# A change to a kernel

A Trainium2 kernel in raw Bass. Each change is traced through the code before it is run; then its result is given, and at the end why.

## The inputs

The reference program's inputs, by name, type and shape:

~~~text
x: float32 [8, 112, 512]
ctx_2048: float32 [8, 375, 512]
L0_attn_W_K: float32 [16, 128, 512]
L0_attn_W_Q: float32 [16, 128, 512]
L0_attn_W_V: float32 [16, 128, 512]
L0_attn_W_O: float32 [512, 2048]
L0_xattn_Wq: float32 [512, 512]
L0_xattn_Wk: float32 [512, 512]
L0_xattn_Wv: float32 [512, 512]
L0_ffn_gate_w: float32 [8, 512]
L0_ffn_expert_gate: float32 [8, 352, 512]
L0_ffn_expert_up: float32 [8, 352, 512]
L0_ffn_expert_down: float32 [8, 512, 352]
L0_ffn_shared_gate: float32 [704, 512]
L0_ffn_shared_up: float32 [704, 512]
L0_ffn_shared_down: float32 [512, 704]
~~~

## The kernel

This version passes the check below. Parts that the changes do not touch are left out, as marked.

~~~python
from contextlib import ExitStack
import concourse.bass as bass
from concourse import mybir
F32 = mybir.dt.float32
F32R = mybir.dt.float32r
U32 = mybir.dt.uint32
ALU = mybir.AluOpType
ACT = mybir.ActivationFunctionType
X = mybir.AxisListType.X
NB, T, D, NT = 8, 112, 512, 896
HT = NT // 2
KC = 4
NH, DH = 16, 128
M, MC, MS = 375, 3, 125
XH = 16
VW = 34
NE, NI, NCH = 8, 352, 28
class Queue:
    def __init__(self, name, sem):
        self.name, self.sem, self.n, self.ops, self.met = name, sem, 0, [], {}
    def needs(self, *tokens):
        for t in tokens:
# ... lines 23 to 28 left out
            if self.met.get(key, 0) < value:
                self.met[key] = value
                self.ops.append(("wait", sem, value))
    def __call__(self, fn, *tokens, inc=True):
        self.needs(*tokens)
        if inc:
            self.n += 1
            self.ops.append(("do", fn, self.sem))
            return (self.name, self.sem, self.n)
        self.ops.append(("do", fn, None))
        return None
    def load(self, fn, lane, *tokens):
        self.needs(*tokens)
        lane[2] += 16
        self.ops.append(("dma", fn, lane[1]))
        return (lane[0], lane[1], lane[2])
    def last(self):
        return (self.name, self.sem, self.n) if self.n else None
# ... lines 47 to 56 left out
def decoder_layer(nc, x_d, ctx_d, wqk_d, wv_d, wo_d, wqx_d, wkv_d, gw_d, moe_d, ident_d, mask_d, iota_d, out_d):
    stack = ExitStack()
    with stack:
        place = [nc.sbuf_base + 63 & ~63]
        top = nc.sbuf_usable_end & ~31
        def sb(name, shape, dt):
            n = 4
            for s in shape[1:]:
                n *= s
            t = nc.alloc_sbuf_tensor_at(name, shape, dt, offset=place[0])
            place[0] += n + 31 & ~31
            assert place[0] <= top, (name, place[0], top)
            return t
        banks = [stack.enter_context(nc.psum_tensor(f"bank{i}", [128, 512], F32)) for i in range(8)]
        def queue(name):
            return Queue(name, stack.enter_context(nc.semaphore("q_" + name)))
        pe, act, dve, pool, sp = (queue(n) for n in ("pe", "act", "dve", "pool", "sp"))
        def lane(name):
            return [name, stack.enter_context(nc.semaphore("d_" + name)), 0]
        def mm(out, w, m, start, stop, *needs, inc=False):
            return pe(lambda e: e.matmul(out, w, m, start=start, stop=stop), *needs, inc=inc)
        def mm3(out, w, m, first, last, *needs, inc=False):
            mm(out, w[0], m[0], first, False, *needs)
            mm(out, w[1], m[0], False, False)
            return mm(out, w[0], m[1], False, last, inc=inc)
        def tr(out, in_, idn, *needs, inc=False):
            return pe(lambda e: e.transpose(out, in_, idn), *needs, inc=inc)
        def copy_act(out, in_, *needs):
            return act(lambda e: e.activation(out, in_, ACT.Copy), *needs)
        def copy_dve(out, in_, *needs):
            return dve(lambda e: e.tensor_copy(out, in_), *needs)
        def tt(q, out, a, b, op, *needs):
            return q(lambda e: e.tensor_tensor(out, a, b, op), *needs)
        def split(out, src, *needs, lo=None):
            th = copy_act(out[0], src, *needs)
            return tt(lo or dve, out[1], src, out[0].bitcast(F32), ALU.subtract, th)
        def pair(name, shape):
            return sb(name + "_hi", shape, F32R), sb(name + "_lo", shape, F32R)
        def at(p, *idx):
            return p[0].__getitem__(idx), p[1].__getitem__(idx)
        ident = sb("ident", [128, 128], F32)
        xs = sb("xs", [T, NB, D], F32)
        xT = pair("xT", [128, KC, NT])
# ... lines 100 to 106 left out
        base = place[0]
        act(lambda e: e.preload_act_table_set("natural_log_exp_and_others"), inc=False)
        def rsqrt_start(y, v, t, *free):
            t = act(lambda e: e.activation(y, v, ACT.Ln), t, *free)
            return act(lambda e: e.activation(y, y, ACT.Exp, scale=-0.5), t)
        def rsqrt_end(y, v, tmp, t, *free):
            t = dve(lambda e: e.scalar_tensor_tensor(tmp, y, -0.5, y, ALU.mult, ALU.mult), t, *free)
            t = tt(dve, tmp, tmp, v, ALU.mult, t)
            return dve(lambda e: e.scalar_tensor_tensor(y, tmp, 1.5, y, ALU.add, ALU.mult), t)
# ... lines 116 to 119 left out
        n_xn = [0]
        def ln_stats(rows, j, R, *needs):
            t = dve(lambda e: e.bn_stats(st[0:R, j, :], rows), *needs)
            t = dve(lambda e: e.bn_aggr(mv[0:R, j, :], st[0:R, j, :]), t)
            t = dve(lambda e: e.tensor_scalar(ve[0:R, j:j + 1], mv[0:R, j, 1:2], 1e-5, None, ALU.add), t)
            return rsqrt_start(rstd[0:R, j:j + 1], ve[0:R, j:j + 1], t)
        def ln_apply(rows, j, R, t_rstd, bank, free, x_free, at0):
            i, r = n_xn[0] % xn_use[0], n_rt[0] % 2
            n_xn[0] += 1
            n_rt[0] += 1
            t = rt_free[r] = rsqrt_end(rstd[0:R, j:j + 1], ve[0:R, j:j + 1], rt[r][0:R, 0:1], t_rstd, rt_free[r])
            t = dve(lambda e: e.tensor_scalar(xn[i][0:R, :], rows, mv[0:R, j, 0:1], rstd[0:R, j:j + 1],
                                              ALU.subtract, ALU.mult), t, xn_free[i])
            for k in range(KC):
                tp = tr(bank[:, k * R:(k + 1) * R], xn[i][0:R, k * 128:(k + 1) * 128], ident[0:R, 0:R],
                        t, t_id, free, inc=k == KC - 1)
            xn_free[i] = tp
            return split(at(xT, slice(None), slice(None), slice(at0, at0 + R)),
                         bank[:, 0:KC * R].rearrange("p (k t) -> p k t", k=KC), tp, x_free)
        NA = 7
        xa = sb("xa", [128, NA, D], F32)
        mask = sb("mask", [T, T], F32)
        xn.append(sb("xn1", [128, D], F32))
        wqk_f = [sb(f"wqk_f{i}", [128, KC, 256], F32) for i in range(2)]
        wqk = [pair(f"wqk{i}", [128, KC, 256]) for i in range(2)]
        wv_f = sb("wv_f", [128, KC, 256], F32)
        wv = pair("wv", [128, KC, 256])
        wo_f = sb("wo_f", [128, 2, D], F32)
        wo = pair("wo", [128, 2, D])
        qk = [sb(f"qk{i}", [128, 2, NT], F32) for i in range(2)]
        vv = [sb(f"vv{i}", [T, NB, 256], F32) for i in range(2)]
        sm = [sb(f"sm{i}", [T, 4, T], F32) for i in range(2)]
        pp = [sb(f"pp{i}", [T, 4, T], F32) for i in range(2)]
# ... lines 153 to 157 left out
        end_a = place[0]
        ctx = [pair(f"ctx{i}", [128, KC, MS]) for i in range(2)]
        start_p = place[0]
        assert start_p <= top - 32768
        place[0] = top - 32768
        wkv = pair("wkv", [128, KC, 2, D])
        l_x = [lane(f"x{i}") for i in range(NA)]
        l_c, l_m = lane("ident"), lane("mask")
        l_wqk = [lane("wqk0"), lane("wqk1")]
        l_wv, l_wo, l_wx = lane("wv"), lane("wo"), lane("wx")
        wqk_stage = [None, None]
        wv_stage = wo_stage = None
        PJ, SB_, TB = banks[0:4], banks[4:6], banks[6:8]
        pj_free, s_free, tb_free = [None] * 4, [None] * 2, [None] * 2
        n_pj = [0]
        def pj_next():
            i = n_pj[0] % 4
            n_pj[0] += 1
            return i
        ISQ = 1.0 / float(DH) ** 0.5
        def prep_wqk(h, free):
            i = h % 2
            t = sp.load(lambda e: e.dma_start(wqk_f[i][:, :, :], wqk_d[h]), l_wqk[i], wqk_stage[i])
            t = split(at(wqk[i], slice(None)), wqk_f[i][:, :, :], t, free, lo=pool)
            wqk_stage[i] = t
            return t
        def prep_wv(p, free):
            nonlocal wv_stage
            t = sp.load(lambda e: e.dma_start(wv_f[:, :, :], wv_d[p]), l_wv, wv_stage)
            wv_stage = split(at(wv, slice(None)), wv_f[:, :, :], t, free, lo=pool)
            return wv_stage
        def prep_wo(p, free):
            nonlocal wo_stage
            t = sp.load(lambda e: e.dma_start(wo_f[:, :, :], wo_d[p]), l_wo, wo_stage)
            wo_stage = split(at(wo, slice(None)), wo_f[:, :, :], t, free, lo=pool)
            return wo_stage
        t_wqk = [None] * NH
        t_pj = [None] * NH
# ... lines 196 to 198 left out
        for j in range(4):
            t_x.append(sp.load(lambda e, j=j: e.dma_start(xa[:, j, :], x_d[j]), l_x[j]))
            if j == 0:
                t_id = sp.load(lambda e: e.dma_start(ident[:, :], ident_d), l_c)
        t_xT = [None] * NA
        t_rs = {}
        def norm_first(j):
            tb_free[j % 2] = t_xT[j] = ln_apply(xa[:, j, :], j, 128, t_rs[j], TB[j % 2], tb_free[j % 2], None, 128 * j)
        t_wqk[0] = prep_wqk(0, None)
        for j in range(4, NA):
            t_x.append(sp.load(lambda e, j=j: e.dma_start(xa[:, j, :], x_d[j]), l_x[j]))
        t_wvp = prep_wv(0, None)
        for j in range(NA):
            t_rs[j] = ln_stats(xa[:, j, :], j, 128, t_x[j])
            if j >= 1:
                norm_first(j - 1)
# ... lines 215 to 234 left out
        t_v = [None] * (NH // 2)
        def project_v(p):
            t_done = []
            for b in range(0, NB, 2):
                i = pj_next()
                for c in range(2):
                    for k in range(KC):
                        t = mm3(PJ[i][0:T, c * 256:c * 256 + 256],
                                at(xT, slice(None), k, slice((b + c) * T, (b + c + 1) * T)),
                                at(wv, slice(None), k, slice(None)), k == 0, k == KC - 1,
                                t_wvp, t_xT, pj_free[i], inc=k == KC - 1)
                f = copy_act if b % 4 else copy_dve
                pj_free[i] = f(vv[p % 2][:, b:b + 2, :], PJ[i][0:T, :].rearrange("p (c n) -> p c n", c=2), t,
                               t_av[2 * p - 3] if p >= 2 else None)
                t_done.append(pj_free[i])
            t_v[p] = t_done
            return t
# ... lines 252 to 271 left out
        def normalise(h):
            for g in range(2):
                t = dve(lambda e, g=g: e.reciprocal(rc[g][:, :], rs[g][:, :]), t_sm[g])
                t_pn[g] = tt(dve, pp[g][:, :, :], pp[g][:, :, :],
                             rc[g][:, :].unsqueeze(2).to_broadcast([T, 4, T]), ALU.mult, t)
# ... lines 277 to 287 left out
        def weighted_v(h):
            nonlocal t_z
            o = (h % 2) * 128
            t_done = [t_z]
            for g in range(2):
                i = pj_next()
                for c in range(4):
                    t = mm(PJ[i][:, c * T:(c + 1) * T], vv[h // 2 % 2][:, 4 * g + c, o:o + 128],
                           pt[g][:, c * T:(c + 1) * T], True, True, t_pt[g], t_v[h // 2], pj_free[i], inc=c == 3)
                pj_free[i] = split(at(zT, slice(None), h % 2, slice(g * HT, g * HT + HT)), PJ[i][:, 0:HT], t, t_wo_pe)
            t_av[h] = t
            t_z = pj_free[i]
# ... lines 300 to 309 left out
        t_wkv = []
        def prep_wkv(k, stage):
            t = sp.load(lambda e: e.dma_start(wv_f[:, :, :].rearrange("p a n -> p (a n)"),
                                              wkv_d[:, k * 1024:(k + 1) * 1024]), l_wx, stage)
            t_wkv.append(split(at(wkv, slice(None), k), wv_f[:, :, :].rearrange("p (a b) n -> p a (b n)", a=2),
                               t, lo=pool))
        l_cx = [lane("cx0"), lane("cx1")]
        t_ctx = {}
# ... lines 318 to 321 left out
        for h in range(NH):
# ... lines 323 to 330 left out
            transpose_p(h)
            if h + 1 < NH:
                scores(h + 1)
            weighted_v(h)
            if h + 1 < NH:
                normalise(h + 1)
            if h == NH - 1:
                prep_wkv(3, t_wkv[-1])
                for m in range(2):
                    f = wo_f[:, :, :].rearrange("p a n -> p (a n)")[:, m * 512:m * 512 + 500]
                    t = sp.load(lambda e, f=f, m=m: e.dma_start(f, ctx_d[0, m].rearrange("p a n -> p (a n)")),
                                l_cx[m], wo_stage)
                    t_ctx[0, m] = split(at(ctx[m], slice(None)), f.rearrange("p (a n) -> p a n", a=KC), t, lo=pool)
            if h % 2:
                if h + 1 < NH:
                    t_vpe = project_v(h // 2 + 1)
                project_o(h // 2)
                if h + 1 < NH:
                    t_wop = prep_wo(h // 2 + 1, t_wo_pe)
        l_r = [lane(f"r{b}") for b in range(NB)]
        t_rows = []
        for b in range(NB):
# ... lines 353 to 360 left out
        done_a = [q.last() for q in (pe, act, dve, pool)]
        xn_use[0] = 1
        NU = 2 * NB
        place[0] = start_p
        def sbl(name, shape, dt):
            n = 4
            for s in shape[1:]:
                n *= s
            n = n + 31 & ~31
            for region in regions:
                if region[0] + n <= region[1]:
                    t = nc.alloc_sbuf_tensor_at(name, shape, dt, offset=region[0])
                    region[0] += n
                    return t
            raise AssertionError((name, regions))
        regions = [[base, base + NA * D * 4]]
        ep = []
        for i in range(4):
            ep.append((sbl(f"ep{i}_hi", [MS, 4 * T], F32R), sbl(f"ep{i}_lo", [MS, 4 * T], F32R)))
        regions = [[base + NA * D * 4, end_a], [start_p, top - 32768]]
        def pairl(name, shape):
            return sbl(name + "_hi", shape, F32R), sbl(name + "_lo", shape, F32R)
        kT = [sbl(f"kT{i}", [128, 8, M], F32R) for i in range(2)]
        qT = [sbl(f"qT{i}", [128, 8, 2, T], F32R) for i in range(2)]
        wqx = pairl("wqx", [128, KC, D])
        vb = [sbl(f"vb{i}", [MS, MC, XH, VW], F32R) for i in range(2)]
        kk = [sbl(f"kk{i}", [MS, XH, 4, 16], F32R) for i in range(2)]
        ctx += [pairl(f"ctx{i}", [128, KC, MS]) for i in (2, 3)]
        ctx_f = [sbl(f"ctx_f{i}", [128, KC, MS], F32) for i in range(2)]
        wx_f = sbl("wx_f", [128, 256], F32)
        ee = [sbl(f"ee{i}", [MS, 4 * T], F32) for i in range(2)]
        ep += [pairl(f"ep{i}", [MS, 4 * T]) for i in (4, 5)]
        oo = [sbl(f"oo{i}", [VW, 4 * T], F32) for i in range(2)]
        sq = [sbl(f"sq{i}", [MS, 256], F32) for i in range(2)]
        kn = [sbl(f"kn{i}", [MS, 256], F32) for i in range(2)]
        ss = [sbl(f"ss{i}", [MS, XH], F32) for i in range(2)]
        rr = [sbl(f"rr{i}", [MS, XH], F32) for i in range(2)]
        rq = [sbl(f"rq{i}", [MS, XH], F32) for i in range(2)]
        zz = sbl("zz", [T, 4, 16], F32)
        zc = sbl("zc", [T, 4], F32)
        gw_f = sbl("gw_f", [128, KC, NE], F32)
        gw = pairl("gw", [128, KC, NE])
# ... lines 403 to 405 left out
        ix8 = sbl("ix8", [T, 8], U32)
        ixf = sbl("ixf", [T, 8], F32)
        w2 = sbl("w2", [T, 2], F32)
        cm0 = sbl("cm0", [T, NE], F32)
        cm1 = sbl("cm1", [T, NE], F32)
        comb = sbl("comb", [T, NB, NE], F32)
        iot = sbl("iot", [T, NE], F32)
        t_wqx = []
        t = None
        for k in range(2 * KC):
            t = sp.load(lambda e, k=k: e.dma_start(wx_f[:, :], wqx_d[:, k * 256:(k + 1) * 256]), l_wx, done_a, t)
            t = split(at(wqx, slice(None), k // 2, slice(k % 2 * 256, k % 2 * 256 + 256)), wx_f[:, :], t, done_a, lo=pool)
        t_wqx = t
        t_one = None
        for i in range(2):
            pool(lambda e, i=i: e.memset(vb[i][:, :, :, 32:33].bitcast(F32), 1.0), done_a)
            t_one = pool(lambda e, i=i: e.memset(vb[i][:, :, :, 33:34].bitcast(F32), 0.0), done_a)
        t_zero = [dve(lambda e, i=i: e.memset(qT[i][:, :, :, :].bitcast(F32), 0.0), done_a) for i in range(2)]
        KB, SX, AB, TX = banks[0:2], banks[2:5], banks[5], banks[6:8]
        kb_free, sx_free, tx_free = pj_free[0:2], [pj_free[2], pj_free[3], s_free[0]], list(tb_free)
        ab_free = s_free[1]
        n_kb, n_sx, n_tx, n_ep = [0], [0], [0], [0]
        def turn(c, n):
            i = c[0] % n
            c[0] += 1
            return i
        ctx_stage = [done_a, done_a]
        ctx_use = [None, None, done_a, done_a]
        def load_ctx(b, m):
            n = b * MC + m
            if b >= NB:
                return
            i, j = n % 2, n % 4
            t = sp.load(lambda e: e.dma_start(ctx_f[i][:, :, :], ctx_d[b, m]), l_cx[i], ctx_stage[i])
            ctx_stage[i] = t_ctx[b, m] = split(at(ctx[j], slice(None)), ctx_f[i][:, :, :], t, ctx_use[j], lo=pool)
        vb_free, kT_free, qT_free = [done_a] * 2, [done_a] * 2, [done_a] * 2
        sq_free, kn_free, kk_free = [done_a] * 2, [done_a] * 2, [done_a] * 2
        t_kT, t_qT, t_vb = [None] * NU, [None] * NU, [None] * NU
        rows = {}
        n_row = [0]
        def rms(i, src, R, t):
            t_sq = t = act(lambda e: e.activation(sq[i][0:R, :], src, ACT.Square), t, sq_free[i])
            t = dve(lambda e: e.tensor_reduce(ss[i][0:R, :], sq[i][0:R, :].rearrange("p (h d) -> p h d", d=16),
                                              X, ALU.add), t, kn_free[i])
            sq_free[i] = t
            return t_sq, dve(lambda e: e.tensor_scalar(ss[i][0:R, :], ss[i][0:R, :], 1.0 / 16, 1e-6, ALU.mult, ALU.add), t)
        def kv_rows(u, m):
            if u >= NU:
                return
            b, hf = u // 2, u % 2
            j = (b * MC + m) % 4
            i = turn(n_kb, 2)
            for k in range(KC):
                t = mm3(KB[i][0:MS, :], at(ctx[j], slice(None), k, slice(None)),
                        at(wkv, slice(None), k, hf, slice(None)), k == 0, k == KC - 1,
                        t_ctx[b, m], t_wkv, kb_free[i], inc=k == KC - 1)
            ctx_use[j] = t
            r = turn(n_row, 2)
            src = KB[i][0:MS, 0:256]
            t_sq, t_r = rms(r, src, MS, t)
            v = KB[i][0:MS, 256:512].rearrange("p (h d) -> p h d", d=16)
            vh, vl = vb[u % 2][:, m, :, 0:16], vb[u % 2][:, m, :, 16:32]
            t = copy_act(vh, v, t, vb_free[u % 2], t_one)
            t_r = rsqrt_start(rr[r][0:MS, :], ss[r][0:MS, :], t_r)
            t_vb[u] = tt(dve, vl, v, vh.bitcast(F32), ALU.subtract, t, vb_free[u % 2])
            rows[u, m] = (i, r, src, MS, [t_sq, t_r, t_vb[u]])
            if hf and m < 2:
                load_ctx(b + 1, m + 1)
            if hf and m == 2:
                load_ctx(b + 2, 0)
        def q_rows(u):
            if u >= NU:
                return
            b, hf = u // 2, u % 2
            i = turn(n_kb, 2)
            for k in range(KC):
                t = mm3(KB[i][0:T, 0:256], at(xT, slice(None), k, slice(b * T, (b + 1) * T)),
                        at(wqx, slice(None), k, slice(hf * 256, hf * 256 + 256)), k == 0, k == KC - 1,
                        t_xT2[b], t_wqx, kb_free[i], inc=k == KC - 1)
            t_q_pe[b] = t
            r = turn(n_row, 2)
            t_sq, t_r = rms(r, KB[i][0:T, 0:256], T, t)
            t_r = rsqrt_start(rr[r][0:T, :], ss[r][0:T, :], t_r)
            rows[u, "q"] = (i, r, KB[i][0:T, 0:256], T, [t_sq, t_r])
        def finish_rows(u, m):
            if u >= NU:
                return
            i, r, src, R, t = rows.pop((u, m))
            t = rsqrt_end(rr[r][0:R, :], ss[r][0:R, :], rq[r][0:R, :], t)
            t = tt(dve, kn[r][0:R, :].rearrange("p (h d) -> p h d", d=16), src.rearrange("p (h d) -> p h d", d=16),
                   rr[r][0:R, :].unsqueeze(2).to_broadcast([R, XH, 16]), ALU.mult, t, kn_free[r])
            kb_free[i] = t
            row = kn[r][0:R, :].rearrange("p (h d) -> p h d", d=16)
            twice = row.unsqueeze(2).to_broadcast([R, XH, 2, 16])
            o = kk[r][0:R, :, :, :]
            if m == "q":
                hi, lo, first = o[:, :, 0:2, :], o[:, :, 2:4, :], o[:, :, 0, :]
            else:
                o = o.rearrange("p h (a c) d -> p h a c d", c=2)
                hi, lo, first = o[:, :, :, 0, :], o[:, :, :, 1, :], kk[r][0:R, :, 0, :]
            t = copy_dve(hi, twice, t, kk_free[r])
            first2 = first.bitcast(F32).unsqueeze(2).to_broadcast([R, XH, 2, 16])
            t = tt(dve, lo, twice, first2, ALU.subtract, t)
            kn_free[r] = t
            rows[u, m] = (r, R, t)
        def turn_rows(u, m):
            if u >= NU:
                return
            r, R, t = rows.pop((u, m))
            s = kk[r][0:R, :, :, :].bitcast(F32).rearrange("p (g h) a d -> p g (h a d)", h=2)
            for c in range(2):
                i = turn(n_tx, 2)
                for g in range(4):
                    tp = tr(TX[i][:, g * R:(g + 1) * R], s[:, 4 * c + g, :], ident[0:R, 0:R], t, tx_free[i], inc=g == 3)
                src = TX[i][:, 0:4 * R].rearrange("p (g t) -> p g t", g=4)
                if m == "q":
                    for o in range(2):
                        tx_free[i] = copy_act(qT[u % 2][64 * o:64 * o + 64, 4 * c:4 * c + 4, o, :],
                                              src[64 * o:64 * o + 64], tp, qT_free[u % 2], t_zero)
                    t_qT[u] = tx_free[i]
                else:
                    tx_free[i] = copy_act(kT[u % 2][:, 4 * c:4 * c + 4, m * MS:(m + 1) * MS], src, tp, kT_free[u % 2])
                    t_kT[u] = tx_free[i]
            kk_free[r] = tp
        ee_free, ep_free = [done_a] * 2, [done_a + t_rows] * 6
        oo_free = [done_a] * 2
        probs = {}
        outs = {}
        n_ee = [0]
        n_oo = [0]
        def score_quad(u, q):
            if u >= NU:
                return
            for m in range(MC):
                i = turn(n_sx, 3)
                for c in range(2):
                    t = mm(SX[i][0:MS, c * 2 * T:(c + 1) * 2 * T], kT[u % 2][:, 2 * q + c, m * MS:(m + 1) * MS],
                           qT[u % 2][:, 2 * q + c, :, :], True, True, t_kT[u], t_qT[u], sx_free[i], inc=c == 1)
                if m == MC - 1 and q == 3:
                    kT_free[u % 2] = qT_free[u % 2] = t
                e, p = turn(n_ee, 2), turn(n_ep, 6)
                t = act(lambda en, e=e, i=i: en.activation(ee[e][:, :], SX[i][0:MS, 0:4 * T], ACT.Exp, scale=0.25),
                        t, ee_free[e])
                sx_free[i] = t
                t = copy_dve(ep[p][0][:, :], ee[e][:, :], t, ep_free[p])
                t = tt(pool if m in LO_POOL else dve, ep[p][1][:, :], ee[e][:, :], ep[p][0][:, :].bitcast(F32),
                       ALU.subtract, t, ep_free[p])
                ee_free[e] = t
                probs[u, q, m] = (p, t)
        LO_POOL = (1,)
        def value_quad(u, q):
            nonlocal ab_free
            for c in range(4):
                for m in range(MC):
                    p, t = probs[u, q, m]
                    w = vb[u % 2][:, m, 4 * q + c, :]
                    o = AB[0:VW, c * T:(c + 1) * T]
                    mm(o, w, ep[p][0][:, c * T:(c + 1) * T], m == 0, False, t, t_vb[u], t_one, ab_free)
                    t = mm(o, w, ep[p][1][:, c * T:(c + 1) * T], False, m == MC - 1, inc=c == 3)
                    if c == 3:
                        ep_free[p] = t
            if q == 3:
                vb_free[u % 2] = t
            i = turn(n_oo, 2)
            ab_free = copy_act(oo[i][:, :], AB[0:VW, 0:4 * T], t, oo_free[i])
            outs[u, q] = (i, ab_free)
        t_zz = done_a
        t_row2 = list(t_rows)
        def out_quad(u, q):
            nonlocal t_zz
            b, hf = u // 2, u % 2
            i, t = outs.pop((u, q))
            j = turn(n_tx, 2)
            for c in range(4):
                tp = tr(TX[j][0:T, c * VW:(c + 1) * VW], oo[i][:, c * T:(c + 1) * T], ident[0:VW, 0:VW], t,
                        tx_free[j], inc=c == 3)
            oo_free[i] = tp
            o = TX[j][0:T, 0:4 * VW].rearrange("p (c w) -> p c w", w=VW)
            t0 = dve(lambda e: e.reciprocal(zc[:, :], o[:, :, 32]), tp, t_zz)
            t1 = dve(lambda e: e.tensor_reduce(zz[:, :, :], o[:, :, 0:32].rearrange("p c (a d) -> p c d a", a=2),
                                               X, ALU.add), tp, t_zz)
            tx_free[j] = t1
            t = tt(dve, zz[:, :, :], zz[:, :, :], zc[:, :].unsqueeze(2).to_broadcast([T, 4, 16]), ALU.mult, t0, t1)
            n = (hf * XH + 4 * q) * 16
            t_zz = t_row2[b] = tt(dve, xs[:, b, n:n + 64].rearrange("p (c d) -> p c d", d=16),
                                  xs[:, b, n:n + 64].rearrange("p (c d) -> p c d", d=16), zz[:, :, :], ALU.add,
                                  t, t_row2[b], t_ln[b])
        t_ln = [None] * NB
        t_xT2, t_xT3, t_comb = [None] * NB, [None] * NB, [None] * NB
        t_q_pe = [None] * NB
        t_rt = done_a
        t_n2, t_n3 = {}, {}
        def second_norm(b, part):
            if b >= NB:
                return
            if part == 0:
                t_n2[b] = ln_stats(xs[:, b, :], b, T, t_rows[b], t_xa)
            else:
                j = turn(n_tx, 2)
                tx_free[j] = t_xT2[b] = ln_apply(xs[:, b, :], b, T, t_n2[b], TX[j], tx_free[j], done_a, b * T)
                t_ln[b] = t_xT2[b]
        def third_norm(b, part):
            if b < 0:
                return
            if part == 0:
                t_n3[b] = ln_stats(xs[:, b, :], b, T, t_row2[b])
            else:
                j = turn(n_tx, 2)
                tx_free[j] = t_xT3[b] = ln_apply(xs[:, b, :], b, T, t_n3[b], TX[j], tx_free[j], t_q_pe[b], b * T)
        t_xa = t_xT[NA - 1]
        load_ctx(0, 2)
        load_ctx(1, 0)
        kv_rows(0, 0)
        second_norm(0, 0)
        finish_rows(0, 0)
        kv_rows(0, 1)
        second_norm(0, 1)
        turn_rows(0, 0)
        finish_rows(0, 1)
        kv_rows(0, 2)
        turn_rows(0, 1)
        finish_rows(0, 2)
        q_rows(0)
        turn_rows(0, 2)
        finish_rows(0, "q")
        kv_rows(1, 0)
        turn_rows(0, "q")
        finish_rows(1, 0)
        score_quad(0, 0)
        t = sp.load(lambda e: e.dma_start(gw_f[:, :, :], gw_d), l_wx, t_wqx)
        t_iot = sp.load(lambda e: e.dma_start(iot[:, :], iota_d), l_wx)
        t_gw = split(at(gw, slice(None)), gw_f[:, :, :], t_iot, done_a, lo=pool)
        for u in range(NU):
            n = u + 1
            b, hf = u // 2, u % 2
            score_quad(u, 1)
            q_rows(n)
            turn_rows(n, 0)
            value_quad(u, 0)
            finish_rows(n, "q")
            score_quad(u, 2)
            kv_rows(n, 1)
            value_quad(u, 1)
            out_quad(u, 0)
            if hf == 0:
                third_norm(b - 1, 0)
            finish_rows(n, 1)
            turn_rows(n, "q")
            score_quad(u, 3)
            kv_rows(n, 2)
            value_quad(u, 2)
            out_quad(u, 1)
            if hf == 0:
                second_norm(b + 1, 0)
            finish_rows(n, 2)
            turn_rows(n, 1)
            value_quad(u, 3)
            out_quad(u, 2)
            if hf == 0:
                third_norm(b - 1, 1)
                second_norm(b + 1, 1)
            turn_rows(n, 2)
            kv_rows(n + 1, 0)
            out_quad(u, 3)
            score_quad(n, 0)
            finish_rows(n + 1, 0)
        third_norm(NB - 1, 0)
        third_norm(NB - 1, 1)
        def route(b):
            nonlocal t_rt
            i = turn(n_kb, 2)
            for k in range(KC):
                t = mm3(KB[i][0:T, 0:NE], at(xT, slice(None), k, slice(b * T, (b + 1) * T)),
                        at(gw, slice(None), k, slice(None)), k == 0, k == KC - 1, t_xT3[b], t_gw, kb_free[i],
                        inc=k == KC - 1)
            l = KB[i][0:T, 0:NE]
            t = dve(lambda e: e.tensor_reduce(r1[:, 0:1], l, X, ALU.max, negate=True), t, t_rt)
            t = act(lambda e: e.activation(pr[:, :], l, ACT.Exp, bias=r1[:, 0:1], accum_out=r1[:, 1:2]), t)
            kb_free[i] = t
            t = dve(lambda e: e.reciprocal(r1[:, 2:3], r1[:, 1:2]), t)
            t = dve(lambda e: e.tensor_scalar(pr[:, :], pr[:, :], r1[:, 2:3], None, ALU.mult), t)
            t = dve(lambda e: e.max(mx8[:, :], pr[:, :]), t)
            t0 = dve(lambda e: e.max_index(ix8[:, :], mx8[:, :], pr[:, :]), t)
            t0 = copy_dve(ixf[:, :], ix8[:, :], t0)
            t = tt(dve, r1[:, 3:4], mx8[:, 0:1], mx8[:, 1:2], ALU.add, t)
            t = dve(lambda e: e.tensor_scalar(r1[:, 3:4], r1[:, 3:4], 1e-20, None, ALU.add), t)
            t = dve(lambda e: e.reciprocal(r1[:, 3:4], r1[:, 3:4]), t)
            t = dve(lambda e: e.tensor_scalar(w2[:, :], mx8[:, 0:2], r1[:, 3:4], None, ALU.mult), t)
            ta = dve(lambda e: e.tensor_scalar(cm0[:, :], iot[:, :], ixf[:, 0:1], w2[:, 0:1], ALU.is_equal, ALU.mult),
                     t, t0, t_iot)
            tb = dve(lambda e: e.tensor_scalar(cm1[:, :], iot[:, :], ixf[:, 1:2], w2[:, 1:2], ALU.is_equal, ALU.mult),
                     t, t0)
            t_rt = t_comb[b] = tt(dve, comb[:, b, :], cm0[:, :], cm1[:, :], ALU.add, ta, tb)
# ... lines 699 to 701 left out
        place[0] = base
# ... lines 703 to 710 left out
        AC, GU = banks[0:4], banks[4:8]
# ... lines 712 to 792 left out
def kernel(x, ctx_2048, L0_attn_W_K, L0_attn_W_Q, L0_attn_W_V, L0_attn_W_O, L0_xattn_Wq, L0_xattn_Wk, L0_xattn_Wv,
# ... lines 794 to 798 left out
    def c(a):
        return np.ascontiguousarray(a)
    def inner(a):
        a = np.asarray(a)
        a = np.swapaxes(a, -1, -2)
        a = a.reshape(a.shape[:-2] + (KC, 128, a.shape[-1]))
        return np.swapaxes(a, -2, -3)
    wk, wq, wv = (np.asarray(a) for a in (L0_attn_W_K, L0_attn_W_Q, L0_attn_W_V))
    wqk = inner(np.concatenate([wq, wk], axis=1))
    wvp = inner(wv.reshape(NH // 2, 2 * DH, D))
    wo = np.asarray(L0_attn_W_O).T.reshape(NH // 2, 2, DH, D).transpose(0, 2, 1, 3)
    ctx = inner(np.asarray(ctx_2048).reshape(NB, MC, MS, D))
    wcat = np.concatenate([np.asarray(L0_xattn_Wk), np.asarray(L0_xattn_Wv)], axis=0)
    wcat = wcat.reshape(2, XH, 16, 2, D).transpose(0, 3, 1, 2, 4).reshape(2 * 512, D)
    wkv = inner(wcat).reshape(128, KC * 1024)
    wqx = inner(L0_xattn_Wq).reshape(128, KC * D)
    gw = inner(L0_ffn_gate_w)
# ... lines 816 to 826 left out
    arrays = {
# ... lines 828 to 830 left out
        "iota": np.tile(np.arange(NE, dtype=np.float32), (T, 1)),
    }
    nc = bacc.Bacc("TRN2", target_bir_lowering=False, num_devices=1)
    args = [nc.dram_tensor(k, a.shape, mybir.dt.from_np(a.dtype), kind="ExternalInput").ap() for k, a in arrays.items()]
    out = nc.dram_tensor("out", (NB, T, D), F32, kind="ExternalOutput").ap()
# ... lines 836 to 839 left out
~~~

## The check

Each version is built for the chip and then run in the instruction-level simulator with its race detector on. The run must end, and the outputs must be finite and agree with the reference within bounds. A version can fail by a data race, a semaphore race, a deadlock, NaN or inf, wrong values, a read of memory that it has not written, or a refusal by the build. The simulator fills memory that was never written with NaN and refuses most reads of bytes that still belong to an earlier tile.

## Change 1, to the kernel above

~~~diff
--- before.py
+++ after.py
@@ -134,14 +134,21 @@
                 tp = tr(bank[:, k * R:(k + 1) * R], xn[i][0:R, k * 128:(k + 1) * 128], ident[0:R, 0:R],
                         t, t_id, free, inc=k == KC - 1)
             xn_free[i] = tp
-            return split(at(xT, slice(None), slice(None), slice(at0, at0 + R)),
-                         bank[:, 0:KC * R].rearrange("p (k t) -> p k t", k=KC), tp, x_free)
+            to = at(xT, slice(None), slice(None), slice(at0, at0 + R))
+            src = bank[:, 0:KC * R].rearrange("p (k t) -> p k t", k=KC)
+            return to, src, copy_act(to[0], src, tp, x_free)
+        def ln_rest(to, src, t):
+            return tt(dve, to[1], src, to[0].bitcast(F32), ALU.subtract, t)
         NA = 7
         xa = sb("xa", [128, NA, D], F32)
         mask = sb("mask", [T, T], F32)
         xn.append(sb("xn1", [128, D], F32))
+        place_f = place[0]
         wqk_f = [sb(f"wqk_f{i}", [128, KC, 256], F32) for i in range(2)]
+        wqx_f = nc.alloc_sbuf_tensor_at("wqx_f", [128, KC, D], F32, offset=place_f)
+        place_w = place[0]
         wqk = [pair(f"wqk{i}", [128, KC, 256]) for i in range(2)]
+        wqx = [nc.alloc_sbuf_tensor_at(f"wqx{i}", [128, KC, D], F32R, offset=place_w + i * KC * D * 4) for i in range(2)]
         wv_f = sb("wv_f", [128, KC, 256], F32)
         wv = pair("wv", [128, KC, 256])
         wo_f = sb("wo_f", [128, 2, D], F32)
@@ -164,7 +171,7 @@
         l_x = [lane(f"x{i}") for i in range(NA)]
         l_c, l_m = lane("ident"), lane("mask")
         l_wqk = [lane("wqk0"), lane("wqk1")]
-        l_wv, l_wo, l_wx = lane("wv"), lane("wo"), lane("wx")
+        l_wv, l_wo, l_wx, l_wq, l_g = (lane(n) for n in ("wv", "wo", "wx", "wq", "g"))
         wqk_stage = [None, None]
         wv_stage = wo_stage = None
         PJ, SB_, TB = banks[0:4], banks[4:6], banks[6:8]
@@ -203,7 +210,8 @@
         t_xT = [None] * NA
         t_rs = {}
         def norm_first(j):
-            tb_free[j % 2] = t_xT[j] = ln_apply(xa[:, j, :], j, 128, t_rs[j], TB[j % 2], tb_free[j % 2], None, 128 * j)
+            tb_free[j % 2] = t_xT[j] = ln_rest(*ln_apply(xa[:, j, :], j, 128, t_rs[j], TB[j % 2], tb_free[j % 2],
+                                                        None, 128 * j))
         t_wqk[0] = prep_wqk(0, None)
         for j in range(4, NA):
             t_x.append(sp.load(lambda e, j=j: e.dma_start(xa[:, j, :], x_d[j]), l_x[j]))
@@ -334,6 +342,8 @@
             weighted_v(h)
             if h + 1 < NH:
                 normalise(h + 1)
+            if h == NH - 2:
+                t_wqx = sp.load(lambda e: e.dma_start(wqx_f[:, :, :].rearrange("p a n -> p (a n)"), wqx_d), l_wq, wqk_stage)
             if h == NH - 1:
                 prep_wkv(3, t_wkv[-1])
                 for m in range(2):
@@ -341,6 +351,7 @@
                     t = sp.load(lambda e, f=f, m=m: e.dma_start(f, ctx_d[0, m].rearrange("p a n -> p (a n)")),
                                 l_cx[m], wo_stage)
                     t_ctx[0, m] = split(at(ctx[m], slice(None)), f.rearrange("p (a n) -> p a n", a=KC), t, lo=pool)
+                t_wqx = split([w[:, :, :] for w in wqx], wqx_f[:, :, :], t_wqx, t_pj[NH - 1], lo=pool)
             if h % 2:
                 if h + 1 < NH:
                     t_vpe = project_v(h // 2 + 1)
@@ -377,21 +388,18 @@
         ep = []
         for i in range(4):
             ep.append((sbl(f"ep{i}_hi", [MS, 4 * T], F32R), sbl(f"ep{i}_lo", [MS, 4 * T], F32R)))
-        regions = [[base + NA * D * 4, end_a], [start_p, top - 32768]]
+        regions = [[base + NA * D * 4, place_f], [place_w + 2 * KC * D * 4, end_a], [place_f, place_w], [start_p, top - 32768]]
         def pairl(name, shape):
             return sbl(name + "_hi", shape, F32R), sbl(name + "_lo", shape, F32R)
         kT = [sbl(f"kT{i}", [128, 8, M], F32R) for i in range(2)]
         qT = [sbl(f"qT{i}", [128, 8, 2, T], F32R) for i in range(2)]
-        wqx = pairl("wqx", [128, KC, D])
         vb = [sbl(f"vb{i}", [MS, MC, XH, VW], F32R) for i in range(2)]
         kk = [sbl(f"kk{i}", [MS, XH, 4, 16], F32R) for i in range(2)]
         ctx += [pairl(f"ctx{i}", [128, KC, MS]) for i in (2, 3)]
         ctx_f = [sbl(f"ctx_f{i}", [128, KC, MS], F32) for i in range(2)]
-        wx_f = sbl("wx_f", [128, 256], F32)
-        ee = [sbl(f"ee{i}", [MS, 4 * T], F32) for i in range(2)]
+        ee = [sbl(f"ee{i}", [MS, 4 * T], F32) for i in range(3)]
         ep += [pairl(f"ep{i}", [MS, 4 * T]) for i in (4, 5)]
         oo = [sbl(f"oo{i}", [VW, 4 * T], F32) for i in range(2)]
-        sq = [sbl(f"sq{i}", [MS, 256], F32) for i in range(2)]
         kn = [sbl(f"kn{i}", [MS, 256], F32) for i in range(2)]
         ss = [sbl(f"ss{i}", [MS, XH], F32) for i in range(2)]
         rr = [sbl(f"rr{i}", [MS, XH], F32) for i in range(2)]
@@ -410,12 +418,6 @@
         cm1 = sbl("cm1", [T, NE], F32)
         comb = sbl("comb", [T, NB, NE], F32)
         iot = sbl("iot", [T, NE], F32)
-        t_wqx = []
-        t = None
-        for k in range(2 * KC):
-            t = sp.load(lambda e, k=k: e.dma_start(wx_f[:, :], wqx_d[:, k * 256:(k + 1) * 256]), l_wx, done_a, t)
-            t = split(at(wqx, slice(None), k // 2, slice(k % 2 * 256, k % 2 * 256 + 256)), wx_f[:, :], t, done_a, lo=pool)
-        t_wqx = t
         t_one = None
         for i in range(2):
             pool(lambda e, i=i: e.memset(vb[i][:, :, :, 32:33].bitcast(F32), 1.0), done_a)
@@ -439,86 +441,78 @@
             t = sp.load(lambda e: e.dma_start(ctx_f[i][:, :, :], ctx_d[b, m]), l_cx[i], ctx_stage[i])
             ctx_stage[i] = t_ctx[b, m] = split(at(ctx[j], slice(None)), ctx_f[i][:, :, :], t, ctx_use[j], lo=pool)
         vb_free, kT_free, qT_free = [done_a] * 2, [done_a] * 2, [done_a] * 2
-        sq_free, kn_free, kk_free = [done_a] * 2, [done_a] * 2, [done_a] * 2
+        kn_free, kk_free = [done_a] * 2, [done_a] * 2
         t_kT, t_qT, t_vb = [None] * NU, [None] * NU, [None] * NU
         rows = {}
         n_row = [0]
-        def rms(i, src, R, t):
-            t_sq = t = act(lambda e: e.activation(sq[i][0:R, :], src, ACT.Square), t, sq_free[i])
-            t = dve(lambda e: e.tensor_reduce(ss[i][0:R, :], sq[i][0:R, :].rearrange("p (h d) -> p h d", d=16),
-                                              X, ALU.add), t, kn_free[i])
-            sq_free[i] = t
-            return t_sq, dve(lambda e: e.tensor_scalar(ss[i][0:R, :], ss[i][0:R, :], 1.0 / 16, 1e-6, ALU.mult, ALU.add), t)
-        def kv_rows(u, m):
-            if u >= NU:
-                return
+        kx = "q"
+        def rows_pe(u, m):
             b, hf = u // 2, u % 2
-            j = (b * MC + m) % 4
-            i = turn(n_kb, 2)
-            for k in range(KC):
-                t = mm3(KB[i][0:MS, :], at(ctx[j], slice(None), k, slice(None)),
-                        at(wkv, slice(None), k, hf, slice(None)), k == 0, k == KC - 1,
-                        t_ctx[b, m], t_wkv, kb_free[i], inc=k == KC - 1)
-            ctx_use[j] = t
-            r = turn(n_row, 2)
-            src = KB[i][0:MS, 0:256]
-            t_sq, t_r = rms(r, src, MS, t)
-            v = KB[i][0:MS, 256:512].rearrange("p (h d) -> p h d", d=16)
-            vh, vl = vb[u % 2][:, m, :, 0:16], vb[u % 2][:, m, :, 16:32]
-            t = copy_act(vh, v, t, vb_free[u % 2], t_one)
-            t_r = rsqrt_start(rr[r][0:MS, :], ss[r][0:MS, :], t_r)
-            t_vb[u] = tt(dve, vl, v, vh.bitcast(F32), ALU.subtract, t, vb_free[u % 2])
-            rows[u, m] = (i, r, src, MS, [t_sq, t_r, t_vb[u]])
-            if hf and m < 2:
-                load_ctx(b + 1, m + 1)
-            if hf and m == 2:
-                load_ctx(b + 2, 0)
-        def q_rows(u):
-            if u >= NU:
-                return
-            b, hf = u // 2, u % 2
-            i = turn(n_kb, 2)
-            for k in range(KC):
-                t = mm3(KB[i][0:T, 0:256], at(xT, slice(None), k, slice(b * T, (b + 1) * T)),
-                        at(wqx, slice(None), k, slice(hf * 256, hf * 256 + 256)), k == 0, k == KC - 1,
-                        t_xT2[b], t_wqx, kb_free[i], inc=k == KC - 1)
-            t_q_pe[b] = t
-            r = turn(n_row, 2)
-            t_sq, t_r = rms(r, KB[i][0:T, 0:256], T, t)
-            t_r = rsqrt_start(rr[r][0:T, :], ss[r][0:T, :], t_r)
-            rows[u, "q"] = (i, r, KB[i][0:T, 0:256], T, [t_sq, t_r])
-        def finish_rows(u, m):
-            if u >= NU:
-                return
-            i, r, src, R, t = rows.pop((u, m))
+            i, r = turn(n_kb, 2), turn(n_row, 2)
+            if m == kx:
+                for k in range(KC):
+                    t = mm3(KB[i][0:T, 0:256], at(xT, slice(None), k, slice(b * T, (b + 1) * T)),
+                            at(wqx, slice(None), k, slice(hf * 256, hf * 256 + 256)), k == 0, k == KC - 1,
+                            t_xT2[b], t_wqx, kb_free[i], inc=k == KC - 1)
+                t_q_pe[b] = t
+                rows[u, m] = [i, r, T, t]
+            else:
+                j = (b * MC + m) % 4
+                for k in range(KC):
+                    t = mm3(KB[i][0:MS, :], at(ctx[j], slice(None), k, slice(None)),
+                            at(wkv, slice(None), k, hf, slice(None)), k == 0, k == KC - 1,
+                            t_ctx[b, m], t_wkv, kb_free[i], inc=k == KC - 1)
+                ctx_use[j] = t
+                rows[u, m] = [i, r, MS, t]
+        def rows_square(u, m):
+            i, r, R, t = rows[u, m]
+            src = KB[i][0:R, 0:256]
+            t_s = act(lambda e: e.activation(kn[r][0:R, :], src, ACT.Square), t, kn_free[r])
+            t_v = t_s
+            if m != kx:
+                t_v = copy_act(vb[u % 2][:, m, :, 0:16], KB[i][0:MS, 256:512].rearrange("p (h d) -> p h d", d=16), t,
+                               vb_free[u % 2], t_one)
+            rows[u, m] += [t_s, t_v]
+        def rows_sum(u, m):
+            i, r, R, t, t_s, t_v = rows[u, m]
+            t = dve(lambda e: e.tensor_reduce(ss[r][0:R, :], kn[r][0:R, :].rearrange("p (h d) -> p h d", d=16),
+                                              X, ALU.add), t_s, kn_free[r])
+            rows[u, m][3] = dve(lambda e: e.tensor_scalar(ss[r][0:R, :], ss[r][0:R, :], 1.0 / 16, 1e-6, ALU.mult,
+                                                          ALU.add), t)
+            if m != kx:
+                vh, vl = vb[u % 2][:, m, :, 0:16], vb[u % 2][:, m, :, 16:32]
+                t_vb[u] = tt(dve, vl, KB[i][0:MS, 256:512].rearrange("p (h d) -> p h d", d=16), vh.bitcast(F32),
+                             ALU.subtract, t_v, vb_free[u % 2])
+        def rows_root(u, m):
+            i, r, R, t = rows[u, m][0:4]
+            rows[u, m][3] = rsqrt_start(rr[r][0:R, :], ss[r][0:R, :], t)
+        def rows_finish(u, m):
+            i, r, R, t, t_s, t_v = rows[u, m]
             t = rsqrt_end(rr[r][0:R, :], ss[r][0:R, :], rq[r][0:R, :], t)
-            t = tt(dve, kn[r][0:R, :].rearrange("p (h d) -> p h d", d=16), src.rearrange("p (h d) -> p h d", d=16),
-                   rr[r][0:R, :].unsqueeze(2).to_broadcast([R, XH, 16]), ALU.mult, t, kn_free[r])
+            t = tt(dve, kn[r][0:R, :].rearrange("p (h d) -> p h d", d=16),
+                   KB[i][0:R, 0:256].rearrange("p (h d) -> p h d", d=16),
+                   rr[r][0:R, :].unsqueeze(2).to_broadcast([R, XH, 16]), ALU.mult, t, t_s, t_v, kn_free[r])
             kb_free[i] = t
             row = kn[r][0:R, :].rearrange("p (h d) -> p h d", d=16)
             twice = row.unsqueeze(2).to_broadcast([R, XH, 2, 16])
             o = kk[r][0:R, :, :, :]
-            if m == "q":
+            if m == kx:
                 hi, lo, first = o[:, :, 0:2, :], o[:, :, 2:4, :], o[:, :, 0, :]
             else:
                 o = o.rearrange("p h (a c) d -> p h a c d", c=2)
                 hi, lo, first = o[:, :, :, 0, :], o[:, :, :, 1, :], kk[r][0:R, :, 0, :]
             t = copy_dve(hi, twice, t, kk_free[r])
             first2 = first.bitcast(F32).unsqueeze(2).to_broadcast([R, XH, 2, 16])
-            t = tt(dve, lo, twice, first2, ALU.subtract, t)
-            kn_free[r] = t
-            rows[u, m] = (r, R, t)
-        def turn_rows(u, m):
-            if u >= NU:
-                return
-            r, R, t = rows.pop((u, m))
+            kn_free[r] = rows[u, m][3] = tt(dve, lo, twice, first2, ALU.subtract, t)
+        def rows_turn(u, m):
+            i, r, R, t = rows.pop((u, m))[0:4]
             s = kk[r][0:R, :, :, :].bitcast(F32).rearrange("p (g h) a d -> p g (h a d)", h=2)
             for c in range(2):
                 i = turn(n_tx, 2)
                 for g in range(4):
                     tp = tr(TX[i][:, g * R:(g + 1) * R], s[:, 4 * c + g, :], ident[0:R, 0:R], t, tx_free[i], inc=g == 3)
                 src = TX[i][:, 0:4 * R].rearrange("p (g t) -> p g t", g=4)
-                if m == "q":
+                if m == kx:
                     for o in range(2):
                         tx_free[i] = copy_act(qT[u % 2][64 * o:64 * o + 64, 4 * c:4 * c + 4, o, :],
                                               src[64 * o:64 * o + 64], tp, qT_free[u % 2], t_zero)
@@ -527,15 +521,14 @@
                     tx_free[i] = copy_act(kT[u % 2][:, 4 * c:4 * c + 4, m * MS:(m + 1) * MS], src, tp, kT_free[u % 2])
                     t_kT[u] = tx_free[i]
             kk_free[r] = tp
-        ee_free, ep_free = [done_a] * 2, [done_a + t_rows] * 6
+        ee_free, ep_free = [done_a] * 3, [done_a + t_rows] * 6
         oo_free = [done_a] * 2
         probs = {}
         outs = {}
         n_ee = [0]
         n_oo = [0]
-        def score_quad(u, q):
-            if u >= NU:
-                return
+        LO_POOL = (0, 1)
+        def score_pe(u, q):
             for m in range(MC):
                 i = turn(n_sx, 3)
                 for c in range(2):
@@ -543,17 +536,21 @@
                            qT[u % 2][:, 2 * q + c, :, :], True, True, t_kT[u], t_qT[u], sx_free[i], inc=c == 1)
                 if m == MC - 1 and q == 3:
                     kT_free[u % 2] = qT_free[u % 2] = t
-                e, p = turn(n_ee, 2), turn(n_ep, 6)
+                e = turn(n_ee, 3)
                 t = act(lambda en, e=e, i=i: en.activation(ee[e][:, :], SX[i][0:MS, 0:4 * T], ACT.Exp, scale=0.25),
                         t, ee_free[e])
                 sx_free[i] = t
+                probs[u, q, m] = (e, t)
+        def score_split(u, q):
+            for m in range(MC):
+                e, t = probs[u, q, m]
+                p = turn(n_ep, 6)
                 t = copy_dve(ep[p][0][:, :], ee[e][:, :], t, ep_free[p])
                 t = tt(pool if m in LO_POOL else dve, ep[p][1][:, :], ee[e][:, :], ep[p][0][:, :].bitcast(F32),
                        ALU.subtract, t, ep_free[p])
                 ee_free[e] = t
                 probs[u, q, m] = (p, t)
-        LO_POOL = (1,)
-        def value_quad(u, q):
+        def value_pe(u, q):
             nonlocal ab_free
             for c in range(4):
                 for m in range(MC):
@@ -571,15 +568,18 @@
             outs[u, q] = (i, ab_free)
         t_zz = done_a
         t_row2 = list(t_rows)
-        def out_quad(u, q):
-            nonlocal t_zz
-            b, hf = u // 2, u % 2
+        def out_pe(u, q):
             i, t = outs.pop((u, q))
             j = turn(n_tx, 2)
             for c in range(4):
                 tp = tr(TX[j][0:T, c * VW:(c + 1) * VW], oo[i][:, c * T:(c + 1) * T], ident[0:VW, 0:VW], t,
                         tx_free[j], inc=c == 3)
             oo_free[i] = tp
+            outs[u, q] = (j, tp)
+        def out_add(u, q):
+            nonlocal t_zz
+            b, hf = u // 2, u % 2
+            j, tp = outs.pop((u, q))
             o = TX[j][0:T, 0:4 * VW].rearrange("p (c w) -> p c w", w=VW)
             t0 = dve(lambda e: e.reciprocal(zc[:, :], o[:, :, 32]), tp, t_zz)
             t1 = dve(lambda e: e.tensor_reduce(zz[:, :, :], o[:, :, 0:32].rearrange("p c (a d) -> p c d a", a=2),
@@ -596,81 +596,83 @@
         t_rt = done_a
         t_n2, t_n3 = {}, {}
         def second_norm(b, part):
-            if b >= NB:
-                return
             if part == 0:
                 t_n2[b] = ln_stats(xs[:, b, :], b, T, t_rows[b], t_xa)
+            elif part == 1:
+                j = turn(n_tx, 2)
+                t_n2[b] = (j,) + ln_apply(xs[:, b, :], b, T, t_n2[b], TX[j], tx_free[j], done_a, b * T)
             else:
-                j = turn(n_tx, 2)
-                tx_free[j] = t_xT2[b] = ln_apply(xs[:, b, :], b, T, t_n2[b], TX[j], tx_free[j], done_a, b * T)
-                t_ln[b] = t_xT2[b]
+                j, *rest = t_n2[b]
+                tx_free[j] = t_xT2[b] = t_ln[b] = ln_rest(*rest)
         def third_norm(b, part):
-            if b < 0:
-                return
             if part == 0:
                 t_n3[b] = ln_stats(xs[:, b, :], b, T, t_row2[b])
+            elif part == 1:
+                j = turn(n_tx, 2)
+                t_n3[b] = (j,) + ln_apply(xs[:, b, :], b, T, t_n3[b], TX[j], tx_free[j], t_q_pe[b], b * T)
             else:
-                j = turn(n_tx, 2)
-                tx_free[j] = t_xT3[b] = ln_apply(xs[:, b, :], b, T, t_n3[b], TX[j], tx_free[j], t_q_pe[b], b * T)
+                j, *rest = t_n3[b]
+                tx_free[j] = t_xT3[b] = ln_rest(*rest)
+        def step(new, mid, old, quad, nxt, prev, norm):
+            if prev:
+                out_add(*prev)
+            if old:
+                rows_turn(*old)
+            if mid:
+                rows_sum(*mid)
+                rows_root(*mid)
+            if quad:
+                value_pe(*quad)
+            if nxt:
+                score_pe(*nxt)
+            if mid:
+                rows_finish(*mid)
+            if nxt:
+                score_split(*nxt)
+            if norm:
+                norm[0](*norm[1:])
+            if new:
+                rows_pe(*new)
+                rows_square(*new)
+                u, m = new
+                if u % 2 and m in (0, 1):
+                    load_ctx(u // 2 + 1, m + 1)
+                if u % 2 and m == 2:
+                    load_ctx(u // 2 + 2, 0)
+            if quad:
+                out_pe(*quad)
+            if norm:
+                if norm[2] == 1:
+                    norm[0](norm[1], 2)
         t_xa = t_xT[NA - 1]
         load_ctx(0, 2)
         load_ctx(1, 0)
-        kv_rows(0, 0)
+        t_iot = sp.load(lambda e: e.dma_start(gw_f[:, :, :], gw_d), l_g, done_a)
+        t_iot = sp.load(lambda e: e.dma_start(iot[:, :], iota_d), l_g, done_a)
+        t_gw = split(at(gw, slice(None)), gw_f[:, :, :], t_iot, done_a, lo=pool)
+        items = [(0, 0), (0, 1), (0, 2), (0, kx)]
+        items += [(u, m) for u in range(1, NU) for m in (kx, 0, 1, 2)] + [None] * 8
+        quads = [(u, q) for u in range(NU) for q in range(4)] + [None]
+        norms = {}
+        for b in range(1, NB):
+            norms[2 * b - 2, 0] = (second_norm, b, 0)
+            norms[2 * b - 2, 1] = (second_norm, b, 1)
+            norms[2 * b, 2] = (third_norm, b - 1, 0)
+            norms[2 * b, 3] = (third_norm, b - 1, 1)
         second_norm(0, 0)
-        finish_rows(0, 0)
-        kv_rows(0, 1)
         second_norm(0, 1)
-        turn_rows(0, 0)
-        finish_rows(0, 1)
-        kv_rows(0, 2)
-        turn_rows(0, 1)
-        finish_rows(0, 2)
-        q_rows(0)
-        turn_rows(0, 2)
-        finish_rows(0, "q")
-        kv_rows(1, 0)
-        turn_rows(0, "q")
-        finish_rows(1, 0)
-        score_quad(0, 0)
-        t = sp.load(lambda e: e.dma_start(gw_f[:, :, :], gw_d), l_wx, t_wqx)
-        t_iot = sp.load(lambda e: e.dma_start(iot[:, :], iota_d), l_wx)
-        t_gw = split(at(gw, slice(None)), gw_f[:, :, :], t_iot, done_a, lo=pool)
-        for u in range(NU):
-            n = u + 1
-            b, hf = u // 2, u % 2
-            score_quad(u, 1)
-            q_rows(n)
-            turn_rows(n, 0)
-            value_quad(u, 0)
-            finish_rows(n, "q")
-            score_quad(u, 2)
-            kv_rows(n, 1)
-            value_quad(u, 1)
-            out_quad(u, 0)
-            if hf == 0:
-                third_norm(b - 1, 0)
-            finish_rows(n, 1)
-            turn_rows(n, "q")
-            score_quad(u, 3)
-            kv_rows(n, 2)
-            value_quad(u, 2)
-            out_quad(u, 1)
-            if hf == 0:
-                second_norm(b + 1, 0)
-            finish_rows(n, 2)
-            turn_rows(n, 1)
-            value_quad(u, 3)
-            out_quad(u, 2)
-            if hf == 0:
-                third_norm(b - 1, 1)
-                second_norm(b + 1, 1)
-            turn_rows(n, 2)
-            kv_rows(n + 1, 0)
-            out_quad(u, 3)
-            score_quad(n, 0)
-            finish_rows(n + 1, 0)
+        second_norm(0, 2)
+        LEAD = 6
+        for s in range(LEAD):
+            step(items[s], items[s - 1] if s else None, items[s - 2] if s > 1 else None,
+                 None, quads[0] if s == LEAD - 1 else None, None, None)
+        for s in range(4 * NU):
+            step(items[s + LEAD], items[s + LEAD - 1], items[s + LEAD - 2],
+                 quads[s], quads[s + 1], quads[s - 1] if s else None, norms.get((s // 4, s % 4)))
+        out_add(NU - 1, 3)
         third_norm(NB - 1, 0)
         third_norm(NB - 1, 1)
+        third_norm(NB - 1, 2)
         def route(b):
             nonlocal t_rt
             i = turn(n_kb, 2)
~~~

### Trace

1. Hunks, in order.
- `ln_apply` returns `to, src, copy_act(...)`; the low half moves to `ln_rest` on DVE.
- `wqx_f` (8192 B) overlays both `wqk_f`; `wqx0`/`wqx1` (8192 B each) overlay the `wqk` pairs.
- New lanes are `l_wq` and `l_g`. `norm_first` composes the two halves.
- At h = 14 one load fills `wqx_f`; at h = 15 it is split.
- `regions` becomes four ranges. `wqx`, `wx_f` and `sq` leave the list; `ee` grows to 3.
- Row work splits into `rows_pe`, `rows_square`, `rows_sum`, `rows_root`, `rows_finish`, `rows_turn`; squares go into `kn`.
- Score, output and norm work is split, and `step` with `LEAD = 6` replaces the main loop.

2. Overlay sizes. `wqk_f` is 2 × 4·256·4 = 8192 B, equal to `wqx_f` at 4·512·4. `wqk` is four tiles of 4096 B, 16384 B, equal to two `wqx` of 8192 B. The extents match exactly.

3. Does the load at h = 14 overwrite `wqk_f` before its last read? It waits on `wqk_stage`, both final pool subtracts, and each subtract waited for its ACT copy. `scores(h + 1)` for 15 is issued before this line. `project_qk` and the lines that call `prep_wqk` are left out, but scores of head 15 need that head's projection and hence its weights, so both entries are the final ones.

4. Does the split at h = 15 overwrite `wqk` under PE? The ACT copy waits `t_pj[NH - 1]`, the last projection; PE finishes matmuls in program order, so head 14's are covered too. The pool subtract waits for that ACT copy. Where `t_pj` is assigned is left out; the name and the `None` list show a per-head projection token. `at(wqx, ...)` indexes `p[0]` and `p[1]`, so a list works. `rows_pe` waits `t_wqx`, the low half's token.

5. Regions. The first is mask plus `xn1`, 448 + 2048 = 2496 B; `xn_use[0] = 1` retires `xn1`. `wqx` at `place_w` to `place_w + 16384` is excluded. `[place_f, place_w]` is reused after `done_a`, which holds ACT's and pool's last counts, both past the `wqx_f` reads. Which tiles could be first written unguarded? `ctx_f`, `ee`, `kn`, `kk`, `zz` all begin with `done_a`; `iot` and `gw_f` loads name `done_a`; `ss` and `rr` follow `kn_free`. None is bare.

6. Space. The reusable range loses 16384 B, and demand loses 16384 + 1024 + 2048 − 1792 = 17664 B. The slack grows by 1280 B. Lines 153 to 157 are left out, so the total cannot be formed. Can splitting waste more than that? The 2496 B piece takes one 2016 B `ctx` tile, and small tiles of 32 to 256 B come last and fill tails. Nothing printed shows a refusal.

7. Row pipeline, indices. `(u, "q")` is item 4u and `(u, m)` item 4u+1+m for u ≥ 1. New is at s = index − 6, mid one step later, old two later. The prelude ends with new 5, mid 4, old 3; the loop starts with 6, 5, 4. The last trip s = 63 reads `items[69]` of 72, which is None, and `quads[64]`, None.

8. `KB` and `kn` with two slots. Item at step s takes r; the next same-r item comes at s+2, after `rows_finish` at s+1 set `kb_free[i]` and `kn_free[r]`. Squares now sit in `kn`: the ACT write waits `kn_free[r]`, the last `lo` subtract. The normalising write in `rows_finish` follows the reduction through `tensor_scalar`, then Ln, then Exp, then `rsqrt_end`. The overwrite is ordered.

9. `rows_finish` no longer waits `t_vb[u]`. Is PE released while the `vl` subtract still reads `KB`? That subtract is issued in `rows_sum` on DVE, before the multiply whose count becomes `kb_free`. Reaching that count needs the earlier increment, and the Trainium skill's PSUM page calls the VectorE queue strict FIFO. PE's wait therefore covers both reads.

10. ACT against DVE in one bank. That page says two engines on one bank and quadrant collide, even both reading. DVE's `vl` read waits `t_v`, the later of the two ACT reads; `rows_finish` waits `t_s` and `t_v`. The two engines never share the bank at once.

11. `vb` reuse. `(u, 0)` is new at s = 4u−5; `value_pe(u−2, 3)` is quad 4u−5 in that same step and runs before `rows_square`, so `vb_free` is fresh. For u = 2, s = 3: quad (0,3), then new (2,0). The order inside `step` decides it, and it is right.

12. `kT`, `qT`. `score_pe(u−2, 3)` is `nxt` at 4u−6; the turn of `q` is at 4u−4, of m = 0 at 4u−3. `score_pe(u, 0)` is at 4u−1, the step that turns m = 2 first. For u = 0, prelude step 5 turns `(0, "q")` and then scores. `t_vb[u]` for m = 2 is issued at 4u−2, before `value_pe(u, 0)` at 4u.

13. `ep` and `ee`. Each quad takes three of six `ep`; the set reused at step s was released by `value_pe` in step s−1. `ee` has three, freed by the previous `score_split`. Pool subtracts for m = 0 and 1 touch SBUF only.

14. `TX` with deferred frees. In a norm step: `rows_turn` takes two turns, part 1 takes j, `out_pe` takes the other bank, then part 2 sets `tx_free[j]`. The next step starts with `out_add`, which sets the other bank's token before any turn. No stale free is read. `(j,) + ln_apply(...)` unpacks as `to`, `src`, token.

15. Norm timing. Second norm of b completes at s = 8b−7; its `q` rows are issued at 8b−6, so `t_xT2[b]` exists. For b = 1: s = 1, then s = 2. Third norm of b−1 starts at 8b+2; `out_add(2b−1, 3)` is at 8b. Its `x_free` is `t_q_pe[b−1]`, last set at 8b−10. Block 7 is normed after the final `out_add(NU - 1, 3)`.

16. `load_ctx`. (b+1, m+1) has n = 3b+m+4 and reuses the slot of n−4 = 3b+m, whose matmuls were just issued; (b+2, 0) reuses 3b+2. `ctx_use` is therefore current.

17. Semaphores and cycles. Two DMAs share `l_g`, but the only waits are at 32, the full sum, which the DMA page requires. Every token names an operation already issued, so no cycle can form.

18. Weighing. Left out are FFN code and `needs`, which could hold a use of a removed name; that remains the doubt, with space. The riskiest new access is the `wqx` split over `wqk`, closed by `t_pj[NH - 1]` in its wait. No fault is found; the forecast is that the version passes.

Verdict before the run: it passes the check (chance of passing: 85 in 100).

### Result

The version passed the check.

## Why change 1 passed

A near version failed with a data race:

~~~text
PsumBankConflict: PSUM bank conflict (core 0): DVE READ(bank7) and the earlier PE WRITE(bank7) both use PSUM bank 7, partitions 0-31, and nothing orders them: the earlier instruction is PE instruction #2460 and engine DVE is only synchronized with PE instructions through #2452.
Prior Instruction I-10006 :  PE Matmult out=[dt.float32@bank7_set+375:[[512, 128], [1, 125]]] in=[dt.float32@ident_49_set:[[128, 125], [1, 125]], dt.float32@kk1_118_set+896:[[1024, 125], [1, 128]]] start_tensor_calc=True stop_tensor_calc=True is_transpose=True tile_size=(128, 128) tile_position=(0, 0)  update:S[q_pe]++1
[cut]
~~~

From that version to this one:

~~~diff
--- before.py
+++ after.py
@@ -615,4 +615,6 @@
                 tx_free[j] = t_xT3[b] = ln_rest(*rest)
         def step(new, mid, old, quad, nxt, prev, norm):
+            if prev:
+                out_add(*prev)
             if old:
                 rows_turn(*old)
@@ -622,6 +624,4 @@
             if quad:
                 value_pe(*quad)
-            if prev:
-                out_add(*prev)
             if nxt:
                 score_pe(*nxt)
~~~

The most fragile place is the deferred free of the two `TX` banks. `out_pe` fills `TX[j]` but leaves `tx_free[j]` unset; only `out_add`, one `step` later, reads the bank and sets the token. `rows_turn` takes two turns with `turn(n_tx, 2)`. Since `out_pe` made the last turn before it, the second (`c == 1`) lands on that same bank.

The passing `step` opens with `if prev:` / `out_add(*prev)`, so those transposes wait for the read that empties the bank.

The near version called `rows_turn`, and `value_pe`, before `out_add`. The transposes then waited on a stale `tx_free` and could write while the read was still due. The message fits: #2460 writes bank7 at +375 = 3·125, so `g == 3`, from `kk1` at +896 = 7·128, so `4 * c + g` is 7 and `c` is 1. That is the last transpose of the second turn. The cut message does not print the DVE instruction; it is likely `out_add`'s first read, the `reciprocal` on `TX[j]`.

The deciding wait comes from the code, the pair from the message. The Trainium skill's PSUM page states the chip rule: a TensorE write and a VectorE access to one bank and quadrant at once raise a collision. The near version on a chip: not run.

The trace in hindsight. Step 14 decided it: "The next step starts with `out_add`, which sets the other bank's token before any turn" is the order the near version broke. It could have added that the second turn of `rows_turn` always meets the bank `out_pe` just filled.

Steps 3 and 4 rested on left-out lines: `project_qk`, the `prep_wqk` calls and the place where `t_pj` is set. Step 6 could not form the full space total, and step 18 kept a doubt about FFN code and `needs`. The pass settles these for this build and simulated run, not for the chip.

To carry over. When a split leaves a buffer's free token to be set in a later stage, check that this stage is issued before the next code that takes a turn on the same bank, counting the turns by hand.
